# A change to a kernel

A Trainium2 kernel in raw Bass. Each change is traced through the code before it is run; then its result is given, and at the end why.

## The inputs

From the reference program:

~~~python
kernel_name = 'mk_hybrid_d1_jaxref_r8_1a0f43'
~~~

The reference program's inputs, by name, type and shape:

~~~text
L0_attn_a_x: float32 [2, 1024, 256]
L0_attn_a_Wq: float32 [256, 256]
L0_attn_a_Wk: float32 [256, 256]
L0_attn_a_Wv: float32 [256, 256]
L0_attn_a_Wo: float32 [256, 256]
L0_attn_b_attn_norm_w: float32 [256]
L0_attn_b_Wq: float32 [256, 256]
L0_attn_b_Wk: float32 [256, 256]
L0_attn_b_Wv: float32 [256, 256]
L0_attn_b_conv_q: float32 [256, 4]
L0_attn_b_conv_k: float32 [256, 4]
L0_attn_b_conv_v: float32 [256, 4]
L0_attn_b_Wbeta: float32 [32, 256]
L0_attn_b_out_norm_w: float32 [256]
L0_attn_b_Wout: float32 [256, 256]
L0_attn_b_mlp_norm_w: float32 [256]
L0_attn_b_Wgate: float32 [704, 256]
L0_attn_b_Wup: float32 [704, 256]
L0_attn_b_Wdown: float32 [256, 704]
L0_ffn_w_up_q: int32 [1024, 256]
L0_ffn_w_up_scale: float32 [1024, 4]
L0_ffn_b_up: float32 [1024]
L0_ffn_w_up_lora_a: float32 [256, 16]
L0_ffn_w_up_lora_b: float32 [16, 1024]
L0_ffn_w_down_q: int32 [256, 1024]
L0_ffn_w_down_scale: float32 [256, 16]
L0_ffn_b_down: float32 [256]
L0_ffn_w_down_lora_a: float32 [1024, 16]
L0_ffn_w_down_lora_b: float32 [16, 256]
~~~

## The kernel

This version passes the check below. Parts that the changes do not touch are left out, as marked.

~~~python
import concourse.bass as bass
from concourse import mybir
from contextlib import ExitStack
F32 = mybir.dt.float32
BF16 = mybir.dt.bfloat16
I32 = mybir.dt.int32
ACT = mybir.ActivationFunctionType
ALU = mybir.AluOpType
AX = mybir.AxisListType
B, T, D = 2, 1024, 256
H, DK = 32, 8
W = 128
NB = T // W
BT = B * W
KT = D // 128
HH = D // 128
HPH = H // HH
FF = 1024
FT = FF // 128
RANK = 16
QBLK = 64
INTER = 704
IT = (INTER + 127) // 128
TAPS = 4
C = 4
NC_ = W // C
VH = 2
VR = DK // VH
PAIRS_K = [(i, j) for j in range(C - 1) for i in range(j + 1, C)]
KV = DK + VR
PAIRS_Q = [(i, j) for i in range(C) for j in range(i + 1)]
NPK, NPQ = len(PAIRS_K), len(PAIRS_Q)
# ... lines 33 to 35 left out
SROWS = DK * len(PIECE_PAIRS)
MROW = SROWS
PADROW = SROWS + 3
BIG = 1e30
LOG_EXP_SET = "natural_log_exp_and_others"
SILU_SET = "silu_and_others"
LN_EPS, RMS_EPS, L2_MIN2 = 1e-5, 1e-6, 1e-24
HALF = FT // 2
SUB = 32
# ... lines 45 to 57 stand in the diff
    with ExitStack() as ctx:
        def sb(name, shape, dt=F32):
            return ctx.enter_context(nc.sbuf_tensor(name, shape, dt))
        def sem(name):
            return ctx.enter_context(nc.semaphore(name))
# ... lines 63 to 84 left out
        wdown_b = sb("wdown_b", [128, IT, D])
# ... lines 86 to 88 left out
        w_dn = sb("w_dn", [128, FT, D])
# ... lines 90 to 99 left out
        rstd = sb("rstd", [128, B])
# ... lines 101 to 113 left out
        hid_c = sb("hid_c", [128, HALF, BT])
        sqk = sb("sqk", [128, 2, HH * BT])
        conv = sb("conv", [128, 3, HH * BT])
# ... lines 117 to 119 left out
        q_stack = sb("q_stack", [128, RING, HPH, W], BF16)
# ... lines 121 to 125 left out
        m_rows = sb("m_rows", [3 * HPH, 2, W], BF16)
# ... lines 127 to 142 left out
        lane_buf = sb("lane_buf", [128, NC_ * VR * C * (DK + 1)])
# ... lines 144 to 146 left out
        state = sb("state", [128, NC_ + 1, VR, DK, C + 1])
        out_terms = lane_buf[:, 0:VR * W // 2 * (DK + C)].rearrange("p (v c i e) -> p v c i e", v=VR, i=C, e=DK + C)
# ... lines 149 to 151 left out
        gate = probs[:, 0].rearrange("p (i t) -> p i t", i=2)
        bank = [ctx.enter_context(nc.psum_tensor(f"bank{i}", [128, 512], F32)) for i in range(8)]
        score_bank = (bank[3], bank[4])
        late_bank = (bank[4], bank[7])
# ... lines 156 to 193 left out
        pieces_out = sem("pieces_out")
# ... lines 195 to 202 left out
        m_copied = sem("m_copied")
        m_in = [sem(f"m_in{r}") for r in range(RING)]
# ... lines 205 to 255 left out
        act_ready = sem("act_ready")
        mlp_done = sem("mlp_done")
# ... lines 258 to 264 stand in the diff
        inner = [(i, min(128, INTER - 128 * i)) for i in range(IT)]
        N_UNITS = B * H // 2
# ... lines 267 to 295 left out
        block = ctx.enter_context(nc.Block())
        def terms_of(engine, cs, steps=range(C)):
# ... lines 298 to 305 stand in the diff
                    u_l[:, cs].rearrange("p c v j -> p v c j"), ALU.mult)
            return last
        def x2(n):
# ... lines 309 to 318 stand in the diff
            return (n * NG + g) // RING + 1
        @block.sync
        def _(sp):
            def load_x(n):
                if n >= 2:
                    sp.wait_ge(turned, n * 3 - 3)
                sp.dma_start(x_next, x_v[n:n + 1].rearrange("n p b d -> (n p) b d")).then_inc(x_loaded, 16)
            def load_residual(n):
                sp.wait_ge(x_used, n + 1)
                sp.dma_start(x_in[:], x_v[n:n + 1].rearrange("n p b d -> (n p) b d")).then_inc(x_again, 16)
            def load_stacks(n, g):
                b, hh = divmod(g, HH)
                r = slot(n, g)
                sp.dma_start(q_stack[MROW:MROW + 3, r], a["zero_rows"]).then_inc(stacks_in[r], 16)
# ... lines 333 to 344 left out
            def load_pad(n, r):
                sp.dma_start(k_stack[PADROW:PADROW + 1, r],
                             a["pad_row"][:, n * W:(n + 2) * W].rearrange("a (o t) -> a o t", o=1)
                             .broadcast_to([1, HPH, 2 * W])).then_inc(pad_in[r], 16)
            def next_stacks(n, g):
                sp.wait_ge(scores2, (n * NG + g - RING + 1) * UPG)
# ... lines 351 to 353 left out
            def pieces_to_dram(n):
                sp.wait_ge(piece3, n * 2 + 2)
                for p in range(3):
                    sp.dma_start(q_pieces[n, p].rearrange("h b p t -> p (h b) t"),
                                 pieces[:, 0, p, :].rearrange("p (a t) -> p a t", t=W)).then_inc(pieces_out, 16)
# ... lines 359 to 364 stand in the diff
                             o_l.rearrange("p v c i -> p (v c i)")).then_inc(o_out, 16)
            def outputs_in(n):
                sp.wait_ge(o_out, n * 16 + 16)
                for hh in range(HH):
                    sp.dma_start(o_t[:, hh], lane_o[:, hh].rearrange("b p t -> p b t")).then_inc(o_in, 16)
            def to_lanes_dma(n, after_c):
# ... lines 371 to 375 left out
                sp.wait_ge(silu_ready, n * 3 + 3)
                out(2, lane_v)
                sp.wait_ge(unit_ready, n * 2 + 1)
                out(0, lane_q)
                sp.wait_ge(unit_ready, n * 2 + 2)
                out(1, lane_k)
                sp.wait_ge(lanes_out, n * 96 + 96)
                if after_c:
                    sp.wait_ge(wout_done, n)
                def into(src, dst):
                    sp.dma_start(dst[:].rearrange("p k t -> p (k t)"),
                                 src.rearrange("b hh (h o d) t -> (b hh h) o (d t)", o=1, d=DK)
                                 .broadcast_to([B * H, VH, DK * W])).then_inc(lanes_in, 16)
                into(lane_k, k_l)
                sp.dma_start(v_l.rearrange("p k t -> p (k t)"),
                             lane_v.rearrange("b hh (h v) t -> (b hh h) (v t)", v=VR)).then_inc(lanes_in, 16)
                into(lane_q, q_l)
            def body(t, scan=True, tail=True, following=True, front=True):
# ... lines 394 to 396 left out
                if front:
# ... lines 398 to 410 stand in the diff
                    to_lanes_dma(n, scan)
                if tail:
                    sp.wait_ge(out_ready, t)
                    sp.dma_start(out_v[t - 1:t].rearrange("n p b d -> (n p) b d"), x2(t - 1)
                                 ).then_inc(out_stored, 16)
            for dst, src in early:
                sp.dma_start(dst, src).then_inc(early_in, 16)
            load_x(0)
            for dst, src in consts:
                sp.dma_start(dst, src).then_inc(consts_in, 16)
            sp.wait_ge(zeroed, 1)
            for p in range(3):
                sp.dma_start(k_pieces[0, p, :, :, :, 0].rearrange("h b p t -> p (h b) t"),
                             q_stack[:, 0, 0:HH * B, :]).then_inc(pad_out, 16)
            for dst, src in plain:
                sp.dma_start(dst, src).then_inc(weights_in, 16)
            for i, m in inner:
                sp.dma_start(wdown_b[0:m, i, :], a["wdown_b"][128 * i:128 * i + m, :]).then_inc(weights_in, 16)
            load_residual(0)
            pieces_to_dram(0)
            sp.wait_ge(pieces_out, 144)
            sp.wait_ge(pad_out, 48)
            sp.wait_ge(stack_init, 2)
            for g in range(RING):
                load_stacks(0, g)
# ... lines 436 to 441 stand in the diff
                body(t)
            body(NB - 2, front=False)
            body(NB - 1, following=False, front=False)
            body(NB, scan=False, following=False, front=False)
            sp.wait_ge(out_stored, 16 * NB)
        @block.gpsimd
        def _(pool):
            pool.memset(q_stack[:], 0.0).then_inc(zeroed, 1)
# ... lines 450 to 455 left out
            pool.memset(state[:, NC_], 0.0).then_inc(zeroed, 1)
# ... lines 457 to 472 left out
            def residual(n):
                pool.wait_ge(y_ready, n + 1)
                pool.tensor_tensor(x2(n), x2(n), z(n), ALU.add).then_inc(xy_ready, 1)
# ... lines 476 to 480 left out
            def pair_rows(n):
                pool.wait_ge(pairs_copied, n + 1)
                at = NPK
                for i in range(C):
                    last = pool.tensor_copy(mm_[:, i, 0:i + 1, :], pair_l[:, at:at + i + 1, :])
                    at += i + 1
# ... lines 487 to 507 stand in the diff
            for t in range(1, NB - 1):
                body(t)
            body(NB - 1, following=False)
            body(NB, scan=False, following=False)
        @block.scalar
        def _(act):
            nc.scalar.preload_act_table_set(LOG_EXP_SET)
            act.dma_start(qk_staged, a["wqkv_a"][:, 0:2 * D].rearrange("(k p) n -> p k n", p=128)).then_inc(early_in, 16)
# ... lines 516 to 539 left out
            def norm_next(n):
                act.wait_ge(vars_next, n + 1)
                rsqrt(rstd[:], mv[:, :, 1], lnv[:], 0, 1.0).then_inc(rstd_next, 1)
# ... lines 543 to 551 left out
            def turn_c(n, k):
                act.wait_ge(turned_c, n * 2 + k)
                act.copy(feat_c[:].rearrange("p k b t -> p (k b t)"), bank[7][:]).then_inc(feat_c_ready, 1)
# ... lines 555 to 566 left out
            def values_out(n):
                act.wait_ge(qkv_done, n * 3 + 3)
                for b in range(B):
                    last = act.copy(v_ext[:, b, 1, :, 0:DK],
                                    bank[6][:, b * D:(b + 1) * D].rearrange("p (h d) -> p h d", d=DK))
                last.then_inc(v_done, 1)
# ... lines 573 to 584 stand in the diff
                               scale=float(DK) ** -0.5).then_inc(exp_done, 1)
            def out_rows(n, g):
                act.wait_ge(pv_done, n * NG + g + 1)
# ... lines 588 to 601 stand in the diff
                        if u == NEXT_AT["queries"]:
                            piece_first(n + 1, 0, after_p)
                        if u == NEXT_AT["keys"]:
                            piece_first(n + 1, 1, after_p)
                        for s in range(2):
                            if u == NEXT_AT["second"] + s:
                                piece_second(n + 1, s)
                            if u == NEXT_AT["third"] + s:
# ... lines 610 to 622 stand in the diff
                act.wait_ge(hid_done, n * FT + i + 1)
                act.activation(hid[:, i, :], bank[1 + i % 2][:, 0:BT], ACT.Relu,
                               bias=b_up[:, i:i + 1]).then_inc(hid_ready, 1)
            def norms_z(n):
# ... lines 627 to 630 left out
                rsqrt(rstd[:], lnv[:], lnt[:], 1, 1.0 / D).then_inc(sq_rstd, 1)
# ... lines 632 to 644 left out
            def silu_twice(n, s):
                act.wait_ge(conv_ready, n * 3 + s + 1)
                done(act.activation(conv[:, s], conv[:, s], ACT.Silu))
                act.activation(conv[:, s], conv[:, s], ACT.Silu).then_inc(silu_ready, 1)
                if s < 2:
                    act.wait_ge(silu_ready, n * 3 + s + 1)
                    act.activation(sqk[:, s], conv[:, s], ACT.Square).then_inc(sq_ready, 1)
            def l2_norms(n):
                for s in range(2):
                    act.wait_ge(ss_done, n * 2 + s + 1)
                    done(act.activation(sqk[:, s], bank[1 + s][:], ACT.Relu, bias=eps[:, 2:3]))
                    done(act.activation(sqk[:, s], sqk[:, s], ACT.Ln, bias=eps[:, 3:4]))
                    act.activation(sqk[:, s], sqk[:, s], ACT.Exp, scale=-0.5).then_inc(rn_ready, 1)
            def pairs_out(n):
                act.wait_ge(pairs_done, n + 1)
                act.copy(pair_l.rearrange("p a c -> p (a c)"), bank[6][:]).then_inc(pairs_copied, 1)
            def output_squares(n):
                act.wait_ge(o_in, n * 32 + 32)
                act.activation(o_n, o_t, ACT.Square).then_inc(osq_ready, 1)
            def output_rstd(n):
                act.wait_ge(oss_done, n + 1)
                rsqrt(rs_o[:], bank[6][:, 0:BT], rs_o[:], 1, 1.0 / D).then_inc(ors_ready, 1)
            def y_stats(n):
                act.wait_ge(y_ready, n + 1)
                for b in range(B):
                    done(act.activation(sq[:], z(n)[:, b], ACT.Square, accum_out=lnv_y[:, b:b + 1]))
                rsqrt(rstd_y[:], lnv_y[:], lnt_y[:], 1, 1.0 / D).then_inc(rstd_y_ready, 1)
            def y_scale(n):
                act.wait_ge(rstd_y_ready, n + 1)
                act.wait_ge(o_turned, min(n + 3, NB) * NG)
                for b in range(B):
                    last = act.activation(tok_c[:, b], z(n)[:, b], ACT.Copy, scale=rstd_y[:, b:b + 1])
                last.then_inc(tok_c_ready, 1)
            def gate_of(n, i):
                m = inner[i][1]
                act.wait_ge(gu_done, n * IT + i + 1)
                if i >= 2:
                    act.wait_ge(act_ready, n * IT + i - 1)
                act.activation(gate[0:m, i % 2], late_bank[i % 2][0:m, 0:BT], ACT.Silu).then_inc(gate_ready, 1)
            def norm_c(n):
                act.wait_ge(var_c_ready, n + 1)
# ... lines 686 to 709 stand in the diff
                    gate_of(s, 2)
# ... lines 711 to 720 left out
                if following:
                    norms_z(n)
                    turn_a(n, 3)
# ... lines 724 to 731 stand in the diff
                    raw_of(n, 2)
                    if scan:
# ... lines 734 to 762 stand in the diff
            for k in range(KT):
                last = act.copy(wqkv_a[:, k, 0:2 * D].rearrange("p (a d h) -> p a d h", d=DK, h=HPH),
                                qk_staged[:, k].rearrange("p (a h d) -> p a d h", d=DK, h=HPH))
# ... lines 766 to 775 left out
            values_out(0)
# ... lines 777 to 782 stand in the diff
            for t in range(1, NB - 2):
                body(t)
            body(NB - 2, front=False)
            body(NB - 1, following=False, front=False)
            body(NB, scan=False, following=False, front=False)
        MAX_AT = {}
# ... lines 789 to 797 stand in the diff
            def mark(ins):
# ... lines 799 to 824 left out
            def norm_next_vars(n):
                dve.wait_ge(x_loaded, n * 16 + 16)
                variance(x_next, stats, mv, vars_next)
            def norm_next_apply(n):
                subtract_scale(x_next, tok_next, mv, rstd, rstd_next, n + 1).then_inc(tok_next_ready, 1)
# ... lines 830 to 835 left out
            def max_piece(n, g, step, before):
# ... lines 837 to 848 left out
            def max_pieces(n, g):
                before = None
                for step in range(4):
                    before = max_piece(n, g, step, before)
# ... lines 853 to 912 left out
            def products(n, hh):
# ... lines 914 to 917 left out
                at = 0
# ... lines 919 to 929 left out
            def til_first(n):
                dve.wait_ge(lanes_in, n * 48 + 48)
                dve.wait_ge(beta_ready, n + 1)
                for src, width, lo in ((k_l, DK, 0), (v_l, VR, DK)):
                    last = dve.scalar_tensor_tensor(
                        out=til[:, :, :, lo:lo + width].rearrange("p c i k -> p k (c i)"), in0=src[:], scalar=-1.0,
                        in1=beta_l[:].rearrange("p (o t) -> p o t", o=1).broadcast_to([128, width, W]),
                        op0=ALU.mult, op1=ALU.mult)
                mark(last)
            def pair_scale(n):
                dve.wait_ge(pairs_copied, n + 1)
                bc = beta_l[:].rearrange("p (c i) -> p i c", i=C)
                at = 0
                for j in range(C - 1):
                    m = C - 1 - j
                    last = dve.scalar_tensor_tensor(out=pair_l[:, at:at + m, :], in0=pair_l[:, at:at + m, :], scalar=-1.0,
                                                    in1=bc[:, j + 1:C], op0=ALU.mult, op1=ALU.mult)
                    at += m
                mark(last)
                done(dve.tensor_copy(state[:, 0, :, :, C], state[:, NC_, :, :, C]))
            def til_column(n, j):
                m = C - 1 - j
                at = PAIRS_K.index((j + 1, j))
                g = pair_l[:, at:at + m, :].rearrange("p i (c o) -> p c i o", o=1).broadcast_to([128, NC_, m, KV])
                done(dve.tensor_tensor(tmp_til[:, :, 0:m], g, til[:, :, j:j + 1].broadcast_to([128, NC_, m, KV]), ALU.mult))
                last = dve.tensor_tensor(til[:, :, j + 1:C], til[:, :, j + 1:C], tmp_til[:, :, 0:m], ALU.add)
                if j == C - 2:
                    mark(last)
                    dve.wait_ge(vstep, steps)
                    dve.nop().then_inc(tm_ready, 1)
                else:
                    done(last)
# ... lines 962 to 968 stand in the diff
                        max_unit(n + dn, u)
                if at in OUT_AT:
                    out_scale(n, OUT_AT[at])
                return before
            def scan(n, lo, hi, following, front):
# ... lines 974 to 978 left out
                for c in range(lo, hi):
                    at = mark(dve.tensor_tensor(
# ... lines 981 to 986 left out
                    at = mark(dve.tensor_reduce(u_l[:, c], first[:, c], AX.X, ALU.add))
# ... lines 988 to 990 left out
                    at = mark(dve.tensor_tensor(
# ... lines 992 to 997 left out
                    at = mark(dve.tensor_reduce(state[:, c + 1, :, :, C], state[:, c], AX.X, ALU.add))
# ... lines 999 to 1004 left out
            def reduce_terms(half):
                cs = slice(half * NC_ // 2, (half + 1) * NC_ // 2)
# ... lines 1007 to 1011 left out
            def second_terms(i, before):
                if i == 0:
                    dve.wait_ge(vstep, before)
                return mark(terms_of(dve, slice(NC_ // 2, NC_), range(i, i + 1)))
            def second_sums(before):
                dve.wait_ge(vstep, before)
                reduce_terms(1).then_inc(o_ready, 1)
            def output_norm(n):
                dve.wait_ge(ors_ready, n + 1)
                dve.wait_ge(oss_done, n + 1)
                for hh in range(HH):
                    last = dve.scalar_tensor_tensor(out=o_n[:, hh].rearrange("p b t -> p (b t)"),
                                                    in0=o_t[:, hh].rearrange("p b t -> p (b t)"), scalar=-1.0,
                                                    in1=rs_o[:], op0=ALU.mult, op1=ALU.mult)
                last.then_inc(on_ready, 1)
            def y_of(n):
                dve.wait_ge(wout_done, n + 1)
                dve.tensor_tensor(flat2(z(n)), bank[6][:], flat2(z(n)), ALU.add).then_inc(y_ready, 1)
# ... lines 1030 to 1038 stand in the diff
                dve.wait_ge(xy_ready, n + 1)
                done(dve.tensor_tensor(flat2(x2(n)), bank[5][:], flat2(x2(n)), ALU.add))
                variance(x2(n), stats_c, mv_c, var_c_ready)
            def third_apply(n):
                subtract_scale(x2(n), tok_c, mv_c, rstd_c, rstd_c_ready, n + 1).then_inc(tok_c_ready, 1)
            def result(n):
                dve.wait_ge(ffn_c_done, n + 1)
                dve.wait_ge(x3b_ready, n + 1)
                dve.tensor_tensor(flat2(x2(n)), bank[5][:], flat2(x2(n)), ALU.add).then_inc(out_ready, 1)
            def body(t, has_scan=True, tail=True, following=True, front=True):
# ... lines 1049 to 1064 stand in the diff
                    other = None
# ... lines 1066 to 1072 stand in the diff
                    out_scale(n, 3)
                    dve.wait_ge(o_scaled, n * 4 + 4)
# ... lines 1075 to 1093 left out
                if has_scan:
                    step = first_sums(t)
                if tail:
                    act_of(s, 2)
                for i in range(C):
                    if has_scan:
                        step = second_terms(i, step)
# ... lines 1101 to 1110 left out
                    z_of(n)
                if front:
# ... lines 1113 to 1139 stand in the diff
            dve.nop().then_inc(x_used, 1)
            dve.wait_ge(early_in, 16 * (len(early) + 2))
            norm_next_vars(0)
            dve.tensor_scalar(nidentb[:], ident[:], -1.0, None, ALU.mult).then_inc(nident_ready, 1)
            norm_next_apply(0)
# ... lines 1145 to 1147 left out
            dve.tensor_scalar(q_stack[:], q_stack[:], stack_cols[:, 0:1], None, ALU.add).then_inc(stack_init, 1)
# ... lines 1149 to 1168 left out
            dve.wait_ge(weights_in, 16 * (len(plain) + IT))
            for k in range(KT):
                for w, i in ((wqkv_b[:, k], 0), (wbeta[:, k], 0), (wout_b[:, k], 1), (wgu[:, k], 2)):
                    last = dve.tensor_scalar(w, w, norm_w[:, i, k:k + 1], None, ALU.mult)
            last.then_inc(weights_scaled, 1)
            for g in range(DONE_EARLY):
# ... lines 1175 to 1180 stand in the diff
            for t in range(1, NB - 2):
                body(t)
            body(NB - 2, front=False)
# ... lines 1184 to 1186 left out
        def _(pe):
            f = feat[:].rearrange("p k b t -> p k (b t)")
            fc = feat_c[:].rearrange("p k b t -> p k (b t)")
            def turn(src, dst_bank):
                for k in range(KT):
                    for b in range(B):
                        at = (k * B + b) * W
                        last = pe.transpose(dst_bank[:, at:at + W], src[:, b, k * 128:(k + 1) * 128], ident[:])
                return last
            def turn_a(n, k):
                pe.wait_ge(tok_ready, n * 3 + k)
                turn(tok, bank[0]).then_inc(turned, 1)
                pe.wait_ge(feat_ready, n * 3 + k)
            def turn_next(n):
                pe.wait_ge(tok_next_ready, n + 1)
                turn(tok_next, bank[7]).then_inc(turned_next, 1)
            def turn_c(n, k):
                pe.wait_ge(tok_c_ready, n * 2 + k)
                turn(tok_c, bank[7]).then_inc(turned_c, 1)
            def to_tokens(dst, src, w, tiles):
                for b in range(B):
                    for k, m in tiles:
# ... lines 1209 to 1220 stand in the diff
                    pe.wait_ge(feat_next, n + 1)
                    if n >= 2:
                        pe.wait_ge(pairs_copied, n - 1)
                for hh in range(HH):
                    for k in range(KT):
                        last = pe.matmul(bank[6 + s][:, hh * BT:(hh + 1) * BT],
                                         wqkv_a[:, k, s * D + hh * 128:s * D + (hh + 1) * 128],
                                         fc[:, k], start=(hh == 0 and k == 0), stop=(k == KT - 1),
                                         skip_group_check=True)
                last.then_inc(qkv_done, 1)
            def leave_out(n, s, j, piece, rest):
                pe.wait_ge(piece, n * 2 + s + 1)
                pe.matmul(bank[6 + s][:], nidentb[:], pieces[:, s, j], start=False, stop=True,
                          skip_group_check=True).then_inc(rest, 1)
# ... lines 1235 to 1266 left out
            def turn_max(n, g):
                pe.wait_ge(mpieces_ready, n * NG + g + 1)
                if n or g:
                    pe.wait_ge(m_copied, n * NG + g)
                if g == DONE_EARLY and n + 1 < NB:
                    pe.wait_ge(piece3, n * 2 + 4)
                pe.transpose(max_bank[0:3 * HPH, 0:W], mpieces[:, g].rearrange("p j h -> p (j h)"),
                             identb[:]).then_inc(m_turned, 1)
            def scores(n, u):
                g, v = divmod(u, UPG)
                r = slot(n, g)
# ... lines 1278 to 1284 stand in the diff
                pe.matmul(pb[:], identb[:], tri_mask[:].rearrange("p (o t) -> p o t", o=1)
                          .broadcast_to([128, 2, 2 * W]), start=True, stop=False, skip_group_check=True)
                for hp in range(2):
                    for kb in range(2):
                        at = (hp * 2 + kb) * W
                        last = pe.matmul(pb[:, at:at + W], k_stack[:, r, 2 * v + hp, kb * W:(kb + 1) * W],
                                         q_stack[:, r, 2 * v + hp, :], start=False, stop=True,
                                         skip_group_check=True)
                last.then_inc(scores2, 1)
            def values(n, u):
                g, v = divmod(u, UPG)
                pe.wait_ge(exp_done, n * N_UNITS + u + 1)
                if v == 0 and g:
                    pe.wait_ge(o_copied, n * NG + g)
# ... lines 1299 to 1307 left out
            def turn_out(n, g):
                pe.wait_ge(o_copied, n * NG + g + 1)
                if g:
                    pe.wait_ge(o_scaled, n * NG + g)
# ... lines 1312 to 1314 left out
            def attention(n, after_p, front):
                pe.wait_ge(v_done, n + 1)
                for u in range(N_UNITS + 1):
                    dn, *vs = PASS1.get(u, (2,))
                    if dn == 0 or dn == 1 and front:
                        for v in vs:
# ... lines 1321 to 1328 stand in the diff
                        if u == NEXT_AT["queries"]:
                            queries_keys(n + 1, 0)
                        if u == NEXT_AT["keys"]:
                            queries_keys(n + 1, 1)
                        for s in range(2):
                            if u == NEXT_AT["second"] - 1 + s:
                                leave_out(n + 1, s, 0, piece1, rest1)
                            if u == NEXT_AT["third"] - 1 + s:
# ... lines 1337 to 1342 stand in the diff
                        values(n, u - 1)
# ... lines 1344 to 1353 left out
                turn(tok, bank[0]).then_inc(turned, 1)
# ... lines 1355 to 1361 stand in the diff
                    pe.wait_ge(max_done, (n + 1) * N_UNITS + 2 * UPG)
# ... lines 1363 to 1366 left out
            def ffn_up(n, i):
                if i >= 2:
                    pe.wait_ge(hid_ready, n * FT + i - 1)
                for k in range(KT):
                    last = pe.matmul(bank[1 + i % 2][:, 0:BT], w_up[:, k, i * 128:(i + 1) * 128],
                                     f[:, k], start=(k == 0), stop=(k == KT - 1))
                last.then_inc(hid_done, 1)
# ... lines 1374 to 1380 stand in the diff
                    for k in range(KT):
                        last = pe.matmul(bank[4][b * H * VH:(b + 1) * H * VH, 0:W], wbeta[:, k, :], feat[:, k, b, :],
                                         start=(k == 0), stop=(k == KT - 1))
                last.then_inc(projb_done, 1)
# ... lines 1385 to 1394 left out
            def square_sums(n):
                for s in range(2):
                    pe.wait_ge(raw_ready, n * 3 + s + 1)
                    pe.wait_ge(sq_ready, n * 2 + s + 1)
                    pe.matmul(bank[1 + s][:], head_sum[:], sqk[:, s], start=True, stop=True).then_inc(ss_done, 1)
            def pairs(n):
                if n:
                    pe.wait_ge(y_ready, n)
                for hh in range(HH):
                    pe.wait_ge(prod_ready, n * HH + hh + 1)
                    for b in range(B):
                        g = b * HH + hh
                        last = pe.matmul(bank[6][:], to_lanes[:, g], prodk[:, hh, b].rearrange("p a c -> p (a c)"),
                                         start=(hh == 0 and b == 0), stop=(hh == HH - 1 and b == B - 1))
                last.then_inc(pairs_done, 1)
# ... lines 1410 to 1417 left out
            def output_product(n):
                pe.wait_ge(on_ready, n + 1)
                pe.wait_ge(ors_ready, n + 1)
                to_tokens(bank[6], o_n.rearrange("p k b t -> p k (b t)"), wout_b,
                          [(k, 128) for k in range(KT)]).then_inc(wout_done, 1)
            def gate_up(n, i):
# ... lines 1424 to 1426 left out
                if i >= 2:
                    pe.wait_ge(act_ready, n * IT + i - 1)
                for g in range(2):
                    for k in range(KT):
                        last = pe.matmul(late_bank[i % 2][0:m, g * BT:(g + 1) * BT],
                                         wgu[:, k, g * INTER + 128 * i:g * INTER + 128 * i + m],
                                         fc[:, k], start=(k == 0), stop=(k == KT - 1))
# ... lines 1434 to 1440 stand in the diff
                        pe.wait_ge(feat_c_ready, n * 2 + 2)
                        if following:
                            pe.wait_ge(beta_exp, n + 3)
                    if i >= 2:
                        pe.wait_ge(hid_c_ready, n * FT + i - 1)
                    for k in range(KT):
# ... lines 1447 to 1463 stand in the diff
                    for i in range(3):
# ... lines 1465 to 1475 left out
                    ffn_down(n)
# ... lines 1477 to 1505 stand in the diff
            pe.wait_ge(early_in, 16 * (len(early) + 2))
# ... lines 1507 to 1603 left out
~~~

## The check

Each version is built for the chip and then run in the instruction-level simulator with its race detector on. The run must end, and the outputs must be finite and agree with the reference within bounds. A version can fail by a data race, a semaphore race, a deadlock, NaN or inf, wrong values, a read of memory that it has not written, or a refusal by the build. The simulator fills memory that was never written with NaN and refuses most reads of bytes that still belong to an earlier tile.

## Change 1, to the kernel above

~~~diff
--- before.py
+++ after.py
@@ -45,13 +45,13 @@
 SPAN = W + SUB
 VE = DK + 1
 RING = 3
-BEGIN = 8
-PASS1 = {14: (0, 0, 1), 15: (0, 2, 3), 16: (0, 4, 5), 17: (0, 6, 7)}
-PASS1.update({25 + v: (1, v) for v in range(8)})
+BEGIN = 5
+PASS1 = {13: (0, 0, 1), 14: (0, 2, 3), 15: (0, 4, 5), 16: (0, 6, 7)}
+PASS1.update({20 + v: (1, v) for v in range(8)})
 DONE_EARLY = 3
-NEXT_AT = {"rstd": 3, "turn": 6, "queries": 8, "keys": 9, "second": 11, "third": 13}
-PAIRS_AT = 4
-TURN_AT = 20
+NEXT_AT = {"turn": 1, "queries": 3, "keys": 4, "second": 6, "third": 8}
+TURN_AT = 19
+TURN_NEXT_AT = 30
 UPG = HPH // 2
 NG = B * HH
 def layer_program(nc, a):
@@ -258,7 +258,6 @@
         x3b_ready = sem("x3b_ready")
         hid_c_done = sem("hid_c_done")
         hid_c_ready = sem("hid_c_ready")
-        ffn_c_half = sem("ffn_c_half")
         ffn_c_done = sem("ffn_c_done")
         out_ready = sem("out_ready")
         out_stored = sem("out_stored")
@@ -298,8 +297,13 @@
             qc = q_l[:].rearrange("p k (c i) -> p i c k", i=C)
             n_c = cs.stop - cs.start
             for i in steps:
-                for v in range(VR):
-                    engine.tensor_tensor(out_terms[:, v, :, i, 0:DK], state[:, cs, v, :, C], qc[:, i, cs, :], ALU.mult)
+                if engine is nc.vector:
+                    engine.tensor_tensor(out_terms[:, :, :, i, 0:DK],
+                                         state[:, cs, :, :, C].rearrange("p c v k -> p v c k"),
+                                         qc[:, i:i + 1, cs, :].broadcast_to([128, VR, n_c, DK]), ALU.mult)
+                else:
+                    for v in range(VR):
+                        engine.tensor_tensor(out_terms[:, v, :, i, 0:DK], state[:, cs, v, :, C], qc[:, i, cs, :], ALU.mult)
                 last = engine.tensor_tensor(
                     out_terms[:, :, :, i, DK:DK + C],
                     mm_[:, i, :, cs].rearrange("p j (o c) -> p o c j", o=1).broadcast_to([128, VR, n_c, C]),
@@ -309,10 +313,13 @@
             return x2_ring[:, n % 3]
         def z(n):
             return z_ring[:, n % 2]
-        def inner_tile(m, i):
+        def late_tile(n, m, i):
             if i < HALF:
                 return hid_c[0:m, i]
-            return conv[0:m, 2, (i - HALF) * BT:(i - HALF + 1) * BT]
+            at = (i - HALF) * BT
+            if n < NB - 2:
+                return lane_buf[0:m, VR * W // 2 * (DK + C) + at:VR * W // 2 * (DK + C) + at + BT]
+            return conv[0:m, 1:3].rearrange("p s t -> p (s t)")[:, at:at + BT]
         def slot(n, g):
             return (n * NG + g) % RING
         def turns(n, g):
@@ -359,6 +366,10 @@
                     for late in range(2):
                         sp.dma_start(k_pieces[n + late, p, :, :, :, 1 - late].rearrange("h b p t -> p (h b) t"),
                                      pieces[:, 1, p, :].rearrange("p (a t) -> p a t", t=W)).then_inc(pieces_out, 16)
+            def load_max(n, g):
+                sp.wait_ge(m_copied, n * NG + g + 1)
+                sp.dma_start(q_stack[MROW:MROW + 3, slot(n, g)],
+                             m_rows[:, g % 2, :]).then_inc(m_in[slot(n, g)], 16)
             def outputs_out(n):
                 sp.wait_ge(o_ready, n + 1)
                 sp.dma_start(lane_o.rearrange("b hh (h v) t -> (b hh h) (v t)", v=VR),
@@ -398,13 +409,19 @@
                     pieces_to_dram(n + 1)
                     sp.wait_ge(pieces_out, n * 144 + 288)
                     next_stacks(n + 1, 0)
+                if following:
+                    load_max(n, 3)
+                if front:
                     next_stacks(n + 1, 1)
+                    load_max(n + 1, 0)
                     next_stacks(n + 1, 2)
+                    load_max(n + 1, 1)
                 if scan:
                     outputs_out(t)
                     outputs_in(t)
                 if front:
                     load_residual(n + 1)
+                    load_max(n + 1, 2)
                 if n + 2 < NB:
                     load_x(n + 2)
                 if following:
@@ -436,6 +453,8 @@
                 load_pad(0, g)
             sp.wait_ge(tok_next_ready, 1)
             load_x(1)
+            for g in range(DONE_EARLY):
+                load_max(0, g)
             body(-1, scan=False, tail=False)
             body(0, tail=False)
             for t in range(1, NB - 2):
@@ -487,21 +506,26 @@
                 last.then_inc(pairs_kept, 1)
             def values_til(n):
                 pool.wait_ge(tm_ready, n + 1)
+                if n >= 2:
+                    pool.wait_ge(ffn_c_done, n - 1)
                 pool.tensor_copy(first[:, :, :, :, DK], til[:, :, :, DK:KV].rearrange("p c i v -> p c v i")
                                  ).then_inc(til_ready, 1)
             def body(t, scan=True, tail=True, following=True):
                 nonlocal steps
                 steps = 0
                 if scan:
-                    pair_rows(t)
-                    values_til(t)
                     first_terms(t)
                 if following:
                     ffn_bias(t + 1)
+                if scan and following:
+                    residual(t)
                 if tail:
                     ffn_bias_c(t - 1)
-                if scan:
+                if scan and not following:
                     residual(t)
+                if following:
+                    pair_rows(t + 1)
+                    values_til(t + 1)
                 pool.sem_clear(gstep)
             body(-1, scan=False, tail=False)
             body(0, tail=False)
@@ -573,12 +597,8 @@
             def max_rows(n, g):
                 act.wait_ge(m_turned, n * NG + g + 1)
                 if n * NG + g >= 2:
-                    act.wait_ge(m_in[slot(n, g - 2)], turns(n, g - 2) * 48)
+                    act.wait_ge(m_in[slot(n, g - 2)], turns(n, g - 2) * 16)
                 act.copy(m_rows[:, g % 2], max_bank[0:3 * HPH, 0:W]).then_inc(m_copied, 1)
-                act.wait_ge(m_copied, n * NG + g + 1)
-                for j in range(3):
-                    act.dma_start(q_stack[MROW + j:MROW + j + 1, slot(n, g)], m_rows[j * HPH:(j + 1) * HPH, g % 2, :]
-                                  ).then_inc(m_in[slot(n, g)], 16)
             def exp_of(n, u):
                 act.wait_ge(scores2, n * N_UNITS + u + 1)
                 act.activation(probs[:, u % 2], score_bank[u % 2][:], ACT.Exp,
@@ -588,14 +608,9 @@
                 if g:
                     act.wait_ge(o_turned, n * NG + g)
                 act.copy(o_rows, bank[5][:]).then_inc(o_copied, 1)
-            def attention(n, after_p, front):
+            def attention(n, after_p, tail, front):
                 for u in range(N_UNITS):
                     exp_of(n, u)
-                    if front:
-                        if u == NEXT_AT["rstd"]:
-                            norm_next(n + 1)
-                    if u == PAIRS_AT and after_p:
-                        pairs_out(n - 1)
                     if front:
                         if u == NEXT_AT["turn"]:
                             turn_next(n + 1)
@@ -610,13 +625,16 @@
                                 piece_third(n + 1, s)
                     if u == TURN_AT:
                         max_rows(n, 3)
+                    if u == TURN_NEXT_AT and front:
+                        max_rows(n + 1, 0)
                     if u and u % UPG == 0:
                         out_rows(n, u // UPG - 1)
                 out_rows(n, NG - 1)
                 done(act.copy(v_ext[:, :, 0, :, 0:DK], v_ext[:, :, 1, :, 0:DK]))
+                if tail:
+                    y_scale(n - 2)
                 turn_a(n, 1)
                 if front:
-                    max_rows(n + 1, 0)
                     values_out(n + 1)
                     max_rows(n + 1, 1)
             def relu_a(n, i):
@@ -686,24 +704,21 @@
                 rsqrt(rstd_c[:], mv_c[:, :, 1], lnv_c[:], 0, 1.0).then_inc(rstd_c_ready, 1)
             def relu_c(n, i):
                 act.wait_ge(hid_c_done, n * FT + i + 1)
-                if i == HALF:
-                    act.wait_ge(ffn_c_half, n + 1)
-                act.activation(hid_c[:, i % HALF, :], late_bank[i % 2][:, 0:BT], ACT.Relu,
+                act.activation(late_tile(n, 128, i), late_bank[i % 2][:, 0:BT], ACT.Relu,
                                bias=b_up[:, i:i + 1]).then_inc(hid_c_ready, 1)
             def body(t, scan=True, tail=True, following=True, front=True):
                 nonlocal steps
                 steps = 0
                 n, s = t + 1, t - 1
                 if following:
-                    attention(n, scan, front)
-                elif scan:
-                    pairs_out(t)
-                if tail:
-                    y_scale(s)
+                    attention(n, scan, tail, front)
+                if tail:
+                    if not following:
+                        y_scale(s)
+                    turn_c(s, 1)
                 if following:
                     norm_a(n, 1)
                 if tail:
-                    turn_c(s, 1)
                     nc.scalar.preload_act_table_set(SILU_SET)
                     gate_of(s, 0)
                     gate_of(s, 1)
@@ -724,8 +739,6 @@
                     beta_exp_of(n)
                     raw_of(n, 0)
                     raw_of(n, 1)
-                if tail:
-                    norm_c(s)
                 if front:
                     max_rows(n + 1, 2)
                 if following:
@@ -734,29 +747,26 @@
                         output_squares(t)
                         output_rstd(t)
                     nc.scalar.preload_act_table_set(SILU_SET)
+                    for i in range(3):
+                        silu_twice(n, i)
+                    nc.scalar.preload_act_table_set(LOG_EXP_SET)
+                if tail:
+                    norm_c(s)
+                if following:
+                    l2_norms(n)
+                    if scan:
+                        y_stats(t)
                 if tail:
                     turn_c(s, 2)
-                if following:
-                    silu_twice(n, 0)
-                if tail:
-                    relu_c(s, 0)
-                    relu_c(s, 1)
-                if following:
-                    silu_twice(n, 1)
-                if tail:
-                    relu_c(s, 2)
-                    relu_c(s, 3)
-                if following:
-                    silu_twice(n, 2)
-                    nc.scalar.preload_act_table_set(LOG_EXP_SET)
-                    l2_norms(n)
-                if tail:
-                    for i in range(HALF, FT):
+                    for i in range(FT):
                         relu_c(s, i)
-                if scan:
-                    if not following:
-                        output_squares(t)
-                        output_rstd(t)
+                if n + 2 < NB:
+                    norm_next(n + 2)
+                if following:
+                    pairs_out(n)
+                if scan and not following:
+                    output_squares(t)
+                    output_rstd(t)
                     y_stats(t)
                 act.sem_clear(astep)
             act.wait_ge(early_in, 16 * (len(early) + 2))
@@ -777,6 +787,7 @@
             act.wait_ge(weights_in, 16 * (len(plain) + IT))
             for g in range(DONE_EARLY):
                 max_rows(0, g)
+            norm_next(1)
             act.sem_clear(astep)
             body(-1, scan=False, tail=False)
             body(0, tail=False)
@@ -789,9 +800,10 @@
         for step, (dn, *vs) in PASS1.items():
             for at, v in enumerate(vs):
                 MAX_AT[4 * (step - BEGIN) + 1 + 2 * at] = (dn, v + (0 if dn else DONE_EARLY * UPG))
-        PIECES_AT = {4 * (18 - BEGIN) + k: (0, 3, k) for k in range(4)}
+        PIECES_AT = {4 * (17 - BEGIN) + k: (0, 3, k) for k in range(4)}
+        PIECES_AT.update({4 * (28 - BEGIN) + k: (1, 0, k) for k in range(4)})
         OUT_AT = {4 * (step - BEGIN) + 2: g for g, step in enumerate((11, 19, 27))}
-        CUTS = N_UNITS + 1 - BEGIN, 28, 29, NC_
+        CUTS = N_UNITS + 1 - BEGIN, 30, 31, NC_
         @block.vector
         def _(dve):
             steps = 0
@@ -962,7 +974,8 @@
             def between(n, at, before, front):
                 if at in PIECES_AT:
                     dn, g, step = PIECES_AT[at]
-                    before = max_piece(n + dn, g, step, before)
+                    if front or not dn:
+                        before = max_piece(n + dn, g, step, before)
                 if at in MAX_AT:
                     dn, u = MAX_AT[at]
                     if front or not dn:
@@ -1030,9 +1043,7 @@
             def act_of(n, i):
                 m = inner[i][1]
                 dve.wait_ge(gate_ready, n * IT + i + 1)
-                if i == HALF and n + 3 < NB:
-                    dve.wait_ge(pieces_out, n * 144 + 576)
-                dve.tensor_tensor(inner_tile(m, i), late_bank[i % 2][0:m, BT:2 * BT], gate[0:m, i % 2],
+                dve.tensor_tensor(late_tile(n, m, i), late_bank[i % 2][0:m, BT:2 * BT], gate[0:m, i % 2],
                                   ALU.mult).then_inc(act_ready, 1)
             def third_residual(n):
                 dve.wait_ge(mlp_done, n + 1)
@@ -1049,16 +1060,6 @@
                 nonlocal steps
                 steps = 0
                 n, s = t + 1, t - 1
-                if front:
-                    norm_next_vars(n + 1)
-                if has_scan:
-                    til_first(t)
-                if front:
-                    norm_next_apply(n + 1)
-                if has_scan:
-                    pair_scale(t)
-                    for j in range(C - 1):
-                        til_column(t, j)
                 if has_scan:
                     scan(t, 0, CUTS[0], following, front)
                 else:
@@ -1066,7 +1067,6 @@
                     for at in range(4 * CUTS[0] if following else 0):
                         other = between(n, at, other, front)
                 if front:
-                    max_pieces(n + 1, 0)
                     for u in range(UPG, UPG + 4):
                         max_unit(n + 1, u)
                 if following:
@@ -1113,27 +1113,36 @@
                     for u in range(2 * UPG + 2, 3 * UPG):
                         max_unit(n + 1, u)
                     max_pieces(n + 1, 2)
-                if tail:
-                    third_residual(s)
                 if following:
                     beta_of(n)
                     convolve(n, 0, front)
-                if tail:
-                    third_apply(s)
-                if following:
                     convolve(n, 1, front)
                     if has_scan:
                         output_norm(t)
                     convolve(n, 2, front)
                     keep_taps()
+                if tail:
+                    third_residual(s)
                 if has_scan:
                     if not following:
                         output_norm(t)
                     y_of(t)
+                if tail:
+                    third_apply(s)
                 if following:
                     units(n)
                     products(n, 0)
                     products(n, 1)
+                if n + 2 < NB:
+                    norm_next_vars(n + 2)
+                if following:
+                    til_first(n)
+                if n + 2 < NB:
+                    norm_next_apply(n + 2)
+                if following:
+                    pair_scale(n)
+                    for j in range(C - 1):
+                        til_column(n, j)
                 if tail:
                     result(s)
                 dve.sem_clear(vstep)
@@ -1175,6 +1184,8 @@
                 for u in range(g * UPG, (g + 1) * UPG):
                     max_unit(0, u)
                 max_pieces(0, g)
+            norm_next_vars(1)
+            norm_next_apply(1)
             dve.sem_clear(vstep)
             body(-1, has_scan=False, tail=False)
             body(0, tail=False)
@@ -1209,12 +1220,11 @@
                         last = pe.matmul(dst[:, b * D:(b + 1) * D], src[0:m, k, b * W:(b + 1) * W],
                                          w[0:m, k, :], start=(k == 0), stop=(k == tiles[-1][0]))
                 return last
-            def to_tokens_c(w, tile, tiles, final):
+            def to_tokens_c(n, w, tiles):
                 for b in range(B):
                     for k, m in tiles:
-                        last = pe.matmul(bank[5][:, b * D:(b + 1) * D], tile(m, k)[:, b * W:(b + 1) * W],
-                                         w[0:m, k, :], start=(b == 0 and k == 0), stop=(k == final),
-                                         skip_group_check=True)
+                        last = pe.matmul(bank[5][:, b * D:(b + 1) * D], late_tile(n, m, k)[:, b * W:(b + 1) * W],
+                                         w[0:m, k, :], start=(k == 0), stop=(k == tiles[-1][0]))
                 return last
             def queries_keys(n, s):
                 if s == 0:
@@ -1278,7 +1288,7 @@
                 if u == 0 and n:
                     pe.wait_ge(raw_ready, n * 3)
                 if v == 0:
-                    pe.wait_ge(m_in[r], turns(n, g) * 48)
+                    pe.wait_ge(m_in[r], turns(n, g) * 16)
                 if u >= 2 or n:
                     pe.wait_ge(exp_done, n * N_UNITS + u - 1)
                 pb = score_bank[u % 2]
@@ -1321,8 +1331,6 @@
                             scores_max(n + dn, v + (0 if dn else DONE_EARLY * UPG))
                     if u < N_UNITS:
                         scores(n, u)
-                    if u == PAIRS_AT and after_p:
-                        pairs(n - 1)
                     if front:
                         if u == NEXT_AT["turn"]:
                             turn_next(n + 1)
@@ -1337,6 +1345,8 @@
                                 leave_out(n + 1, s, 1, piece2, rest2)
                     if u == TURN_AT:
                         turn_max(n, 3)
+                    if u == TURN_NEXT_AT and front:
+                        turn_max(n + 1, 0)
                     if u == 1 and n >= 3:
                         pe.wait_ge(out_ready, n - 2)
                     if u:
@@ -1355,7 +1365,6 @@
                 if front:
                     for v in range(UPG + 6, 2 * UPG):
                         scores_max(n + 1, v)
-                    turn_max(n + 1, 0)
                     values_in(n + 1, 0)
                 pe.wait_ge(feat_ready, n * 3 + 1)
                 if front:
@@ -1374,7 +1383,9 @@
             def ffn_down(n):
                 pe.wait_ge(hid_ready, n * FT + FT)
                 to_tokens(bank[3], hid, w_dn, [(k, 128) for k in range(FT)]).then_inc(ffn_done, 1)
-            def beta_in(n, front):
+            def beta_in(n, tail, front):
+                if tail:
+                    pe.wait_ge(act_ready, (n - 1) * IT)
                 if front:
                     pe.wait_ge(max_done, (n + 1) * N_UNITS + DONE_EARLY * UPG)
                 for b in range(B):
@@ -1434,7 +1445,7 @@
                 last.then_inc(gu_done, 1)
             def mlp_down(n):
                 pe.wait_ge(act_ready, n * IT + IT)
-                to_tokens_c(wdown_b, inner_tile, inner, IT - 1).then_inc(mlp_done, 1)
+                to_tokens_c(n, wdown_b, inner).then_inc(mlp_done, 1)
             def ffn_c_up(n, lo, hi, following):
                 for i in range(lo, hi):
                     if i == 0:
@@ -1447,17 +1458,13 @@
                         last = pe.matmul(late_bank[i % 2][:, 0:BT], w_up[:, k, i * 128:(i + 1) * 128],
                                          fc[:, k], start=(k == 0), stop=(k == KT - 1))
                     last.then_inc(hid_c_done, 1)
-            def ffn_c_down(n, half):
-                pe.wait_ge(hid_c_ready, n * FT + (half + 1) * HALF)
-                to_tokens_c(w_dn, lambda m, k: hid_c[0:m, k % HALF],
-                            [(k, 128) for k in range(half * HALF, (half + 1) * HALF)], FT - 1
-                            ).then_inc((ffn_c_half, ffn_c_done)[half], 1)
+            def ffn_c_down(n):
+                pe.wait_ge(hid_c_ready, n * FT + FT)
+                to_tokens_c(n, w_dn, [(k, 128) for k in range(FT)]).then_inc(ffn_c_done, 1)
             def body(t, scan=True, tail=True, following=True, front=True):
                 n, s = t + 1, t - 1
                 if following:
                     attention(n, scan, front)
-                elif scan:
-                    pairs(t)
                 if tail:
                     pe.wait_ge(m_copied, min(n * NG + NG + 2 if front else n * NG + NG, NB * NG))
                     turn_c(s, 1)
@@ -1477,29 +1484,27 @@
                 if front:
                     for v in range(2 * UPG, DONE_EARLY * UPG):
                         scores_max(n + 1, v)
-                if tail:
-                    mlp_down(s)
                 if following:
                     turn_a(n, 3)
-                    beta_in(n, front)
+                    beta_in(n, tail, front)
                     delta_in(n, front)
                     if scan:
                         output_sums(t, front)
                 if tail:
+                    mlp_down(s)
+                if following:
+                    if scan:
+                        output_product(t)
+                    square_sums(n)
+                if tail:
                     if front:
                         pe.wait_ge(m_copied, (n + 1) * NG + DONE_EARLY)
                     turn_c(s, 2)
-                    ffn_c_up(s, 0, HALF, following)
-                if following and scan:
-                    output_product(t)
-                if tail:
-                    ffn_c_up(s, HALF, HALF + 2, following)
-                if following:
-                    square_sums(n)
-                if tail:
-                    ffn_c_down(s, 0)
-                    ffn_c_up(s, HALF + 2, FT, following)
-                    ffn_c_down(s, 1)
+                    ffn_c_up(s, 0, FT, following)
+                if following:
+                    pairs(n)
+                if tail:
+                    ffn_c_down(s)
                 if scan and not following:
                     output_sums(t, front)
                     output_product(t)
~~~

### Trace

1. Hunks in order.
- Constants: `BEGIN` 5, `PASS1` steps 13-16 and 20-27, earlier `NEXT_AT`, `TURN_NEXT_AT = 30`, `PAIRS_AT` gone.
- Semaphore `ffn_c_half` goes.
- `terms_of`: one 4-D vector operation replaces VR operations.
- `late_tile`: `hid_c`, then the `lane_buf` tail or `conv[:, 1:3]`.
- SP: `load_max` takes over the row DMAs, `m_in` 16 instead of 48.
- Pool: `pair_rows` and `values_til` move to the end of the preceding body; `values_til` gains a `ffn_c_done` wait.
- ACT: `pairs_out`, `norm_next`, `norm_c`, `y_stats`, `y_scale`, `turn_c` move.
- DVE: `til_*`, `pair_scale`, `norm_next_*` move to the body's end; `act_of` loses its `pieces_out` wait; `CUTS` 28, 30, 31, 32.
- PE: `pairs(n)`, `mlp_down`, `square_sums` move; `beta_in` gains an `act_ready` wait; `ffn_c_down` becomes one call on bank 5.

2. Extent of `late_tile`. VR = 8 // 2 = 4, so `lane_buf` has 32·4·4·9 = 4608 floats. `out_terms` takes 4·64·12 = 3072. For i = 7, `at` = 768 and the slice is 3840:4096. It fits. The fallback has 2·512 = 1024 floats, exactly four tiles of 256.

3. Does Pool overwrite a late tile? `values_til(n)` writes through `first`, whose allocation is not printed. In body t the late tile belongs to s = n−2, and its last reader is `ffn_c_down(s)`, which raises `ffn_c_done` to s+1 = n−1. The added wait is exactly `ffn_c_done, n - 1`. For n = 1 no tail exists. For s = 6 and 7 the storage is `conv`; those bodies have no convolution, and `til_first(7)` already waited for `lanes_in`, which follows `lanes_out`. Closed for the printed names.

4. `act_of` then `relu_c` on the same tile: `relu_c` waits for `hid_c_done`, and PE issues `ffn_c_up` after `mlp_down`. The Trainium skill states that matmuls complete in program order, so tile 4 has been read. The next `act_of` follows `result(s)`, which waited for `ffn_c_done`. Is the removed `pieces_out` wait needed? It protected `conv[:, 2]`; that name is now used only for s = 6, 7, long after the last pieces left. Closed.

5. `load_max` layout. `mpieces` is turned as `(j h)`, so `m_rows` row j·16+h meets `q_stack[MROW+j, slot, h]`. The destination has 3·16·128 elements, the source 48·128. Each call adds 16, and both waits use `turns * 16`. `max_rows(n+1, 0)` waits for the load of (n, 2), sent in the preceding body; `max_rows(n+1, 1)` waits for (n, 3); `max_rows(n+1, 2)` waits for (n+1, 0). The two `m_rows` halves are guarded.

6. Can SP's queue block? Body: `next_stacks(n+1, 0)` needs 16 score units; `load_max(n, 3)` needs ACT at u = 19; `next_stacks(n+1, 1)` needs 24 units; `load_max(n+1, 0)` needs u = 30; `next_stacks(n+1, 2)` needs 32. `scores(n, 24)` needs (n, 3), which stands ahead of the 24-unit wait. Score-max units of (n+1, 1), run after attention, need a stack sent before the u = 30 wait. The sequence is increasing. The position of `next_stacks(n, 3)` is left out.

7. DVE against PE. Group 3 maxima fall at 33, 35, 37, ..., 47; its pieces at 4·12 = 48..51, before PE's u = 19 turn. Next-group units fall at 61..89, pieces at 92..95, below 4·28 = 112. Turn-out scaling falls at 26, 58, 90, for steps 11, 19, 27. Without `front`, both the units and the new pieces are skipped. No cycle.

8. Bank 6. `queries_keys(n+1, 0)` in attention n waits only for `pairs_copied >= n`, but `pairs(n)` now ran earlier, so n+1 is the count wanted. Is bank 6 overwritten early? The same call waits for `feat_next`, incremented by ACT's `turn_next(n+1)`, issued after `pairs_out(n)`. ACT is strict FIFO by the Trainium skill, and `scores(n, 3)` also waits for exp units 0 and 1, behind that copy. Closed by another wait. `pairs(n)` itself waits `y_ready >= n`, which is `y_of(t)`, so the output product has left bank 6.

9. Bank 7 and bank 4. `turn_next` at u = 1 follows `ffn_c_down`, which waits for all `hid_c_ready`; the last odd ReLU has read bank 7. `beta_in` writes bank 4 after `act_ready >= (n-1)*IT` = (s+1)·IT, so all gate readers are done, which the moved `mlp_down` used to ensure.

10. Bank 5. `mlp_down(s)` finishes before `third_residual(s)`; `ffn_c_down(s)` follows `turn_c(s, 2)`, which needs `third_apply`, after that read. Each column half starts at its k = 0 and finishes before the other half begins; clearing bits keeps data, as the Trainium skill says. The next attention waits `out_ready, n - 2`.

11. End-of-body chain. DVE: `third_residual`, `y_of`, `third_apply`, `units`, `products`, `norm_next_vars(n+2)`, `til_first(n)`, `norm_next_apply`, `pair_scale`. ACT: SiLUs, `norm_c`, `l2_norms`, `y_stats`, `turn_c`, ReLUs, `norm_next`, `pairs_out`. PE: `mlp_down`, `output_product`, `square_sums`, `turn_c`, `ffn_c_up`, `pairs`, `ffn_c_down`. Each ACT wait is met by an earlier DVE or PE item: `rstd_next` comes after the ReLUs, which need only `third_apply`. Pool `residual(t)` waits for `y_of`, then the bias, then the pairs. `load_x(n+2)` waits `turned >= 3(n+1)`, before the new variance. In the prologue `load_x(1)` precedes the `load_max` calls, and `norm_next_vars(1)` has an ACT partner. No cycle.

12. Early piece writes. `piece_first(n+1, 0)` now comes at u = 3; could its buffer still feed the lane DMAs of n? `til_first(n)` waited for `lanes_in`, and the DVE instruction releasing `tok_next_ready` stands behind it; ACT reaches the pieces through `turned_next`. Ordered.

13. `terms_of`: state is [128, 4, 16, 8] after the rearrange, `qc` broadcasts to the same, and output is the same. Three free dimensions, as in the `mm_` operand. `state[:, 0]` for the next block is copied only after `y_of`, behind both term passes. Pool's `gstep` clear comes after `tm_ready`, later than any scan wait; DVE's last `til_column` waits for every mark before its clear.

14. Forecast: a pass is expected. The riskiest new access is the late tile in `lane_buf`, closed against Pool by `pool.wait_ge(ffn_c_done, n - 1)`. Remaining risk lies in aliases among left-out views, such as `tmp_til` and `prodk`, and the unprinted first wait of `scan`.

Verdict before the run: it passes the check (chance of passing: 72 in 100).

### Result

The version deadlocked.

~~~text
DeadlockException: Deadlock detected!
simulate(): machine quiescent with 56 timeline(s) still parked — deadlock:
  core 0 I-1037: parked on SemWait { wait: SyncWait { sync_type: semaphore, id: 200, ant_name: Some("tok_c_ready"), wait_mode: sem_ge_imm, wait_value: Some(14), wait_reg: None }, receive_overhead_ns: 35 }
  core 0 I-15210: parked on SemWait { wait: SyncWait { sync_type: semaphore, id: 200, ant_name: Some("tok_c_ready"), wait_mode: sem_ge_imm, wait_value: Some(14), wait_reg: None }, receive_overhead_ns: 29 }
[cut]
~~~

## Trying a fix

The message names `tok_c_ready` at 14, in both printed waits; the rest is cut. `turn_c` on PE waits for `n * 2 + k`, so one of these is `turn_c(6, 2)`, in `body(7)`, where `following` is false. Thirteen counts come from `y_scale(0)` to `y_scale(6)` and `third_apply(0)` to `third_apply(5)`; the fourteenth is `third_apply(6)`. The change put that call behind `output_norm(7)`, which waits `ors_ready` 8 from `output_rstd(7)`. ACT issues that only after its own `turn_c(6, 2)`, which waits `turned_c` 14 from PE. PE's `output_sums(7)` also stands behind it. The cycle is closed. Step 11 ordered only the body with `following`, where the output chain precedes `turn_c(s, 2)`. A repair can issue `third_apply(s)` before `output_norm(t)` when nothing follows. One DVE call moves; ACT and PE keep their order.

~~~diff
--- before.py
+++ after.py
@@ -1124,9 +1124,11 @@
                 if tail:
                     third_residual(s)
+                    if not following:
+                        third_apply(s)
                 if has_scan:
                     if not following:
                         output_norm(t)
                     y_of(t)
-                if tail:
+                if tail and following:
                     third_apply(s)
                 if following:
~~~

In `body(7)`, `third_residual(6)` releases `norm_c(6)`, then `third_apply(6)` supplies count 14, `turn_c(6, 2)` and the ReLUs run, and ACT and PE reach the output chain for `output_norm(7)`. `body(8)` has no scan, so its order is unchanged. Each body still makes one call, so no count moves. Bodies with `following` keep the changed order. The risk is a race or a wrong value that the stop hid in the `conv` tiles or in left-out aliases; a pass is likely. Chance of passing: 80 in 100.

The patched version passed the check.

The check passes, which bears out the cycle and its cure; no chip ran the patched version. The patch restores the passing kernel's order of `third_apply(s)` before `output_norm(t)` in `body(7)`, and gives up only the moved call there. Moving the output chain on ACT and PE was not tried. The forecast's "Each body still makes one call" is wrong: `body(-1)` and `body(0)` have `tail=False` and make none.

## Why change 1 failed

The rule comes from the code: each engine's program reaches a later line only after its earlier waits, so a producer must not stand behind a wait whose own supplier needs it first. In the passing kernel both `third_residual(s)` and `third_apply(s)` stood before `output_norm(t)`. A chip would hang as well; the Trainium skill's page on debugging hangs names unsatisfiable semaphore waits as a cause. Not run there.

The trace in hindsight. Step 11 went wrong: its "No cycle" follows only bodies where `following` is True. There `output_norm(t)` comes between convolutions, and PE's `output_sums` precedes `turn_c(s, 2)`. Its claim "Each ACT wait is met by an earlier DVE or PE item" was not tried on t = 7, although both printed branches for the draining block show the inversion.

Step 1 listed the DVE hunk without the fact that `third_apply(s)` now follows the branch `if not following: output_norm(t)`. Step 10's order for bank 5 is right, but it does not ask whether the last scan block reaches `third_apply`. Step 13 has the same gap as step 11: it rests the counter clears on `tm_ready` and the last `til_column`, which `body(7)` and `body(8)` do not have. In `body(7)` Pool's `gstep` clear stands behind `residual(7)`, which waits for `y_of(7)`. Step 14 placed the remaining risk in unseen aliases, although the fault is printed.

Steps 8 and 12 are off by one block, without harm here. In `body(t)`, `attention(n)` with `queries_keys(n + 1, 0)` comes before `pairs(n)` and `pairs_out(n)`, so the last pairs before it are those of n−1. The printed wait `pairs_copied >= n` is exactly the one wanted; a wait for n+1 there could not be met. Likewise `piece_first(n + 1, 0)` comes before the lane DMAs of n: the `norm_next_apply(n + 1)` that releases its turn stands behind `til_first(n - 1)`, not `til_first(n)`.

The recounted values in steps 2, 5 and 7 hold. The patched version leaves the lines that those steps read as they were.

To carry over. When a change reorders the items of a multi-engine pipeline body, write each engine's order separately for every flag combination, the draining blocks included, and match each wait with its producer there.
